# A change to a kernel

A Trainium2 kernel in raw Bass. Each change is traced through the code before it is run; then its result is given, and at the end why.

## The inputs

From the reference program:

~~~python
kernel_name = 'mk_xattn_ffn_d1_seqx_r8_72e220'
~~~

The reference program's inputs, by name, type and shape:

~~~text
x: float32 [64, 64, 128]
ctx_1024: float32 [64, 64, 128]
mask_BxS2_ff1: float32 [64, 64]
L0_xattn_wq: float32 [128, 128]
L0_xattn_wk: float32 [128, 128]
L0_xattn_wv: float32 [128, 128]
L0_xattn_ln_gamma: float32 [128]
L0_xattn_ln_beta: float32 [128]
L0_xattn_dense_w: float32 [128, 128]
L0_xattn_dense_b: float32 [128]
L0_ffn_ln1_g: float32 [128]
L0_ffn_ln1_b: float32 [128]
L0_ffn_ln2_g: float32 [128]
L0_ffn_ln2_b: float32 [128]
L0_ffn_Wq: float32 [128, 128]
L0_ffn_bq: float32 [128]
L0_ffn_Wk: float32 [128, 128]
L0_ffn_bk: float32 [128]
L0_ffn_Wv: float32 [128, 128]
L0_ffn_bv: float32 [128]
L0_ffn_Wp: float32 [128, 128]
L0_ffn_bp: float32 [128]
L0_ffn_gate_W: float32 [128, 8]
L0_ffn_gate_b: float32 [8]
L0_ffn_exp_W1: float32 [8, 128, 512]
L0_ffn_exp_b1: float32 [8, 512]
L0_ffn_exp_W2: float32 [8, 512, 128]
L0_ffn_exp_b2: float32 [8, 128]
~~~

## The kernel

This version passes the check below. Parts that the changes do not touch are left out, as marked.

~~~python
from contextlib import ExitStack
import concourse.bass as bass
from concourse import mybir
ALU = mybir.AluOpType
ACT = mybir.ActivationFunctionType
AX = mybir.AxisListType
F32 = mybir.dt.float32
F32R = mybir.dt.float32r
BF16 = mybir.dt.bfloat16
U32 = mybir.dt.uint32
I32 = mybir.dt.int32
P = 128
LANES = (0, 1)
# ... lines 14 to 17 left out
def xattn_attention_moe(nc: bass.Bass, a, out):
    B, S, D = a["x"].shape
    HEADS = 16
    HD = D // HEADS
    TILES = B * S // P
    T = 4
    N = T * P
    GROUPS = TILES // T
    E, _, H = a["L0_ffn_exp_W1"].shape
# ... lines 27 to 31 left out
    TOKENS = B * S
    ROW = D + 2
    BLOCKS = (2 * TOKENS + E * (P - 1)) // P
    SPARE = E * TOKENS
    RING = 8
# ... lines 37 to 44 left out
    with ExitStack() as ctx:
        def sb(name, shape, dt=F32):
            return ctx.enter_context(nc.sbuf_tensor(name, shape, dt))
        def lanes(name, shape, dt=F32):
            return [sb(f"{name}{u}", shape, dt) for u in LANES]
        def sems(names):
            return [ctx.enter_context(nc.semaphore(n)) for n in names.split()]
# ... lines 52 to 66 left out
        before = sb("before", [P, P], BF16)
        ones_bf = sb("ones_bf", [P, P], BF16)
        row0 = sb("row0", [P, T, 2])
        blank = sb("blank", [P, ROW])
        steps128 = sb("steps128", [1, T * GROUPS])
# ... lines 72 to 92 left out
        x_sb, c_sb = [place[0][:, u, :, :] for u in LANES], [place[0][:, 2 + u, :, :] for u in LANES]
# ... lines 94 to 96 left out
        zed, y = [place[3][:, u, :, :] for u in LANES], [place[3][:, 2 + u, :, :] for u in LANES]
# ... lines 98 to 137 left out
        acc = sb("acc", [P, GROUPS, T, D])
        send = lanes("send", [P, T, 2, ROW])
        slot_u = lanes("slot_u", [P, 2, T], U32)
        slot_f = sb("slot_f", [P, 2, T])
        rank = sb("rank", [P, T, E])
        picked = sb("picked", [P, T, E], BF16)
        seen = sb("seen", [P, E])
        seen_bf = sb("seen_bf", [P, E], BF16)
        added = sb("added", [P, E])
        full = sb("full", [1, E, T * GROUPS])
        n_blocks = sb("n_blocks", [1, E])
        part_sum = sb("part_sum", [1, E, E])
        last_block = sb("last_block", [1, E])
        jump = sb("jump", [1, E])
        past = sb("past", [1, BLOCKS, E])
        jumped = sb("jumped", [1, BLOCKS, E])
        block_e = sb("block_e", [1, BLOCKS])
        block_r = sb("block_r", [1, BLOCKS])
        expert_of = sb("expert_of", [1, BLOCKS], I32)
        row_of = sb("row_of", [1, BLOCKS], I32)
        w2 = sb("w2", [P, E, CH, D])
        b1 = sb("b1", [P, E, CH])
        b2 = sb("b2", [P, E, D])
        w1 = [sb(f"w1_{i}", [P, H]) for i in range(4)]
        rows = [sb(f"rows{i}", [P, ROW]) for i in range(RING)]
        hT = lanes("hT", [P, P])
        mid = lanes("mid", [P, CH, P])
        plain = lanes("plain", [P, D])
        back = [sb(f"back{i}", [P, D]) for i in range(4)]
        first = [places[:, i // 2, 2 * (i % 2) + j, :, :] for i in range(GROUPS) for j in range(2)]
        (w_loaded, cT_ps, em2_ok, emb_ok, xpb_ok, xn_ok, kf_ok, out_ok,
         stored, xT_ok, lg_ok, cT_ok, xT_ps, k_ps, qbd_ok, q_ps, vbd_ok, v_ps, qn_ok, qT_ps, kp_ok, vn_ok,
         ks_ps, vp_ok, qr_ok, kv_ps, kvz_ok, qp_ok, au_ps, att_ok, aT_ps, aT_ok, o_ps, h_ok, hT_ps, hT_ok,
         kf_ps, qf_ps, vf_ps, km0_ok, km_ok, s_ps, mx_ok, sm_ps, p_ok, pT_ps, pT_ok, y_ok, pv_ps, yT_ps, yT_ok,
# ... lines 172 to 178 stand in the diff
            "kv_ps kvz_ok qp_ok au_ps att_ok aT_ps aT_ok o_ps h_ok hT_ps hT_ok kf_ps qf_ps vf_ps km0_ok km_ok "
            "s_ps mx_ok sm_ps p_ok pT_ps pT_ok y_ok pv_ps yT_ps yT_ok f_ps a_ok aT2_ps h2T_ok lg_ps consts "
            "w_ready res_ok mid_ps y2_ps sq_ok o2_ok "
# ... lines 182 to 192 stand in the diff
        returned = sems(" ".join(f"returned{i}" for i in range(RING)))
        y_loaded = sems(" ".join(f"y_loaded{i}" for i in range(GROUPS)))
        def col(v):
            return v.rearrange("(p o) -> p o", o=1)
        def row(v):
            return v.rearrange("(o n) -> o n", o=1)
        def t4(ap):
            return ap.rearrange("p (t d) -> p t d", t=T)
        def over_d(ap):
            return ap.unsqueeze(2).broadcast_to([P, ap.shape[1], D])
        def over_t(ap):
            return ap.unsqueeze(1).broadcast_to([ap.shape[0], T, ap.shape[1]])
        def half(b):
            return slice(b * S, b * S + S)
        G1, B1, G2, B2, BQ, BK, GX, BX = (slice(i, i + 1) for i in range(8))
        weights = [
            (w_raw[:, 0, :], a["L0_xattn_wq"]), (w_raw[:, 1, :], a["L0_xattn_wk"]),
            (w_raw[:, 2, :], a["L0_xattn_wv"]), (w_raw[:, 3, :], a["L0_xattn_dense_w"]),
            (db_raw[:, :], row(a["L0_xattn_dense_b"])),
            (gamma_b[:, :], row(a["L0_xattn_ln_gamma"]).broadcast_to([P, D])),
            (beta_b[:, :], row(a["L0_xattn_ln_beta"]).broadcast_to([P, D])),
            (cols[:, GX], col(a["L0_xattn_ln_gamma"])), (cols[:, BX], col(a["L0_xattn_ln_beta"])),
            (wf[:, 0, :], a["L0_ffn_Wq"]), (wf[:, 1, :], a["L0_ffn_Wk"]), (wf[:, 2, :], a["L0_ffn_Wv"]),
            (wf[:, 3, :], a["L0_ffn_Wp"]), (gate_w[:, :], a["L0_ffn_gate_W"]),
            (bv_b[:, :], row(a["L0_ffn_bv"]).broadcast_to([P, D])),
            (bp_b[:, :], row(a["L0_ffn_bp"]).broadcast_to([P, D])),
            (cols[:, G1], col(a["L0_ffn_ln1_g"])), (cols[:, B1], col(a["L0_ffn_ln1_b"])),
            (cols[:, G2], col(a["L0_ffn_ln2_g"])), (cols[:, B2], col(a["L0_ffn_ln2_b"])),
            (cols[:, BQ], col(a["L0_ffn_bq"])), (cols[:, BK], col(a["L0_ffn_bk"])),
            (gb_row[:, :], row(a["L0_ffn_gate_b"])),
        ]
        def schedule(eng, opening, front, slot, finish):
            def beat(k, u):
                fixed = isinstance(k, int)
                nxt = None if fixed and k + 1 >= GROUPS else (k + 1, 1 - u)
                later = None if fixed and k + 2 >= GROUPS else (k + 2, u)
                prev = None if fixed and k < 1 else (k - 1, 1 - u)
                routed = None if fixed and k < 2 else (k - 2, u)
                for n in range(UNITS):
                    slot(n, (k, u), nxt, later, prev, routed)
            opening(0, 0)
            front(0, 0)
            opening(1, 1)
            beat(0, 0)
            beat(1, 1)
            with eng.Fori(0, GROUPS // 2 - 2) as r:
                beat(2 * r + 2, 0)
                beat(2 * r + 3, 1)
            for k in range(GROUPS - 2, GROUPS):
# ... lines 242 to 248 stand in the diff
        send_i = [send[u][:, :, :, D].bitcast(U32) for u in LANES]
        with nc.Block() as block:
            @block.sync
            def _(sp):
                for dst, src in weights:
                    sp.dma_start(dst, src).then_inc(w_loaded, 16)
                def load(u, group):
# ... lines 256 to 263 stand in the diff
                sp.dma_start(b2[:, :, :].rearrange("p e d -> p (e d)"),
                             a["L0_ffn_exp_b2"].rearrange("e d -> (e d)").rearrange("(o n) -> o n", o=1)
                             .broadcast_to([P, E * D])).then_inc(moe_loaded, 16)
                with sp.Fori(0, GROUPS // 2 - 1) as r:
                    for u in LANES:
                        k = 2 * r + u
                        sp.wait_ge(cT_ps, k + 1)
                        sp.wait_ge(em2_ok, k + 1)
                        sp.wait_ge(emb_ok, k + 1)
# ... lines 273 to 281 stand in the diff
                    place_of = sp.value_load(row_of[0:1, bass.ds(i, 1)], min_val=0, max_val=SPARE + (GROUPS - 1) * P)
                    if not (isinstance(i, int) and i < RING):
                        sp.wait_ge(returned[s], turn * 16)
                    sp.dma_start(rows[s][:, :], sorted_dram[bass.ds(place_of, P), :]).then_inc(row_loaded[s], 16)
                    if not (isinstance(i, int) and i < 4):
                        sp.wait_ge(mid_ps, 2 * i - 6)
                    sp.dma_start(w1[s % 4][:, :], a["L0_ffn_exp_W1"][bass.ds(expert, 1)].rearrange("o p h -> (o p) h"))\
                      .then_inc(w1_loaded[s % 4], 16)
                for i in range(RING):
                    load_block(i, i)
                with sp.Fori(1, BLOCKS // RING) as r:
                    for s in range(RING):
                        load_block(r * RING + s, s)
                for i in range(BLOCKS // RING * RING, BLOCKS):
                    load_block(i, i % RING)
                for s in range(RING):
                    sp.wait_ge(returned[s], ((BLOCKS - 1 - s) // RING + 1) * 16)
                for g in range(GROUPS):
                    for j in range(2):
                        sp.dma_start(first[2 * g + j], result_v[g][j]).then_inc(y_loaded[g], 16)
                for g in range(GROUPS):
                    sp.wait_ge(out_ok, g + 1)
                    sp.dma_start(out_v[g], acc[:, g, :, :]).then_inc(stored, 16)
                sp.wait_ge(stored, 16 * GROUPS)
            @block.tensor
            def _(pe):
                F0, F1, F2 = front_bank
                def per_tile(psum, lhsT, rhs):
                    for t in range(T):
                        last = pe.matmul(t4(psum[:, :])[:, t, :], lhsT[:, t * P:t * P + P], rhs, start=True, stop=True)
                    return last
# ... lines 313 to 395 left out
                def scores(k, u, n):
# ... lines 397 to 404 left out
                    pe.matmul(bank_n[:, :], ident_bf[:, :], causal[:, :].unsqueeze(1).broadcast_to([P, HG, S]),
# ... lines 406 to 408 left out
                def subtract_max(k, n):
                    pe.wait_ge(mx_ok, k * UNITS + (n + 1))
                    pe.matmul(score_bank[n % 2][:, :], neg_ident[:, :],
                              mx[:, n % 2, :].unsqueeze(2).broadcast_to([P, HG, S]),
# ... lines 413 to 431 left out
                def y_T(k, u):
                    pe.wait_ge(y_ok, (k + 1) * T)
                    opened = k + 3
                    pe.wait_ge(xT_ok, min(opened, GROUPS) if isinstance(k, int) else opened)
# ... lines 436 to 452 left out
                def ranks(k):
                    pe.wait_ge(picked_ok, k + 1)
                    pe.wait_ge(seen_ok, k + 1)
                    if not (isinstance(k, int) and k == 0):
                        pe.wait_ge(rank_ok, k)
# ... lines 458 to 462 left out
                    pe.matmul(rk, ones_bf[:, :], over_t(seen_bf[:, :]), start=False, stop=True,
                              skip_group_check=True).then_inc(rank_ps, 1)
# ... lines 465 to 480 left out
                def slot(n, unit, nxt, later, prev, routed):
# ... lines 482 to 489 left out
                    if routed and n == 2:
                        ranks(routed[0])
# ... lines 492 to 532 left out
                def finish(k, u):
# ... lines 534 to 539 left out
                    pe.wait_ge(seen_ok, k + 2)
# ... lines 541 to 546 left out
                def rows_T(i, s):
                    pe.wait_ge(row_loaded[s], ((i - s) // RING + 1) * 16)
                    if not (isinstance(i, int) and i < 2):
                        pe.wait_ge(rT_ok, i - 1)
                    pe.transpose(turned[s % 2][:, 0:P], rows[s][:, 0:D], ident[:, :]).then_inc(rT_ps, 1)
                def middle(i, s):
                    pe.wait_ge(rT_ok, i + 1)
                    pe.wait_ge(w1_loaded[s % 4], ((i - s % 4) // 4 + 1) * 16)
                    if not (isinstance(i, int) and i < 2):
                        pe.wait_ge(mid_ok, CH * (i - 1))
                    for c in range(CH):
                        last = pe.matmul(hidden[2 * (s % 2) + c // 2][:, c % 2 * P:c % 2 * P + P],
                                         w1[s % 4][:, c * P:c * P + P], hT[s % 2][:, :], start=True, stop=True)
                        if c % 2:
                            last.then_inc(mid_ps, 1)
                def output(i, s):
                    expert = pe.value_load(expert_of[0:1, bass.ds(i, 1)], min_val=0, max_val=E - 1)
                    if not (isinstance(i, int) and i < 2):
                        pe.wait_ge(y2_ok, i - 1)
                    for c in range(CH):
                        pe.wait_ge(mid_ok, CH * i + c + 1)
                        last = pe.matmul(result[s % 2][:, 0:D], mid[s % 2][:, c, :],
                                         w2[:, bass.ds(expert, 1), c, :].rearrange("p o d -> p (o d)"),
                                         start=c == 0, stop=c == CH - 1)
                    last.then_inc(y2_ps, 1)
                def block_of(i, s):
                    fixed = isinstance(i, int)
                    if not (fixed and i + 1 >= BLOCKS):
                        middle(i + 1, (s + 1) % RING)
                    if not (fixed and i + 2 >= BLOCKS):
# ... lines 577 to 583 stand in the diff
                for i in range(2):
                    block_of(i, i)
                with pe.Fori(0, (BLOCKS - 2) // RING) as r:
                    for s in range(RING):
                        block_of(r * RING + s + 2, (s + 2) % RING)
                for i in range((BLOCKS - 2) // RING * RING + 2, BLOCKS):
                    block_of(i, i % RING)
            @block.scalar
            def _(act):
                A = nc.scalar.activation
                F0, F1, F2 = front_bank
                def copy_cT(k):
                    act.wait_ge(cT_ps, k + 1)
                    if not (isinstance(k, int) and k == 0):
                        act.wait_ge(v_ps, k)
                    nc.scalar.copy(cT[:, :], end_bank[:, :]).then_inc(cT_ok, 1)
                def copy_xT(k):
                    act.wait_ge(xT_ps, k + 1)
                    if not (isinstance(k, int) and k == 0):
                        act.wait_ge(o_ps, k)
                    nc.scalar.copy(xnT[:, :], end_bank[:, :]).then_inc(xT_ok, 1)
                def squares(k):
                    for w, src, ready in ((1, F1, k_ps), (0, F2, q_ps), (2, F0, v_ps)):
                        act.wait_ge(ready, k + 1)
                        last = A(sq[:, w, :], src[:, :], ACT.Square)
                    last.then_inc(sq_ok, 1)
                def q_relu(k):
                    act.wait_ge(qT_ps, k + 1)
                    A(qp[:, :], F2[:, :], ACT.Relu, bias=cols[:, BX], scale=cols[:, GX]).then_inc(qr_ok, 1)
                def copy_aT(k):
# ... lines 614 to 648 left out
                def second_copy(k, u):
                    act.wait_ge(a_ok, k + 1)
                    nc.scalar.copy(send[u][:, :, 1, 0:D], send[u][:, :, 0, 0:D]).then_inc(copied_ok, 1)
# ... lines 652 to 664 left out
                def slot(n, unit, nxt, later, prev, routed):
                    k, u = unit
                    exp_scores(k, n)
                    if nxt and n == 3:
                        q_relu(nxt[0])
                    if nxt and n == 5:
                        copy_aT(nxt[0])
                    if later and n == 7:
                        copy_cT(later[0])
                    if prev and n == 0:
                        copy_yT(prev[0])
                    copy_pT(k, n)
                    if nxt:
                        if n == 0:
                            squares(nxt[0])
                        if n == 5:
                            square_o(nxt[0])
                    if prev:
                        if n == 5:
                            copy_h2T(prev[0])
                        if n == 6:
                            second_copy(*prev)
                        if n == 7:
                            exp_gap(prev[0])
                    if later and n == 7:
                        copy_xT(later[0])
                    if nxt and n == 7:
                        copy_hT(nxt[0])
                        keys(*nxt)
                def finish(k, u):
                    copy_yT(k)
# ... lines 696 to 706 stand in the diff
                hidden = (bank[2], bank[4], bank[5], bank[6])
                def gelu(i, s):
                    expert = act.value_load(expert_of[0:1, bass.ds(i, 1)], min_val=0, max_val=E - 1)
                    if not (isinstance(i, int) and i < 2):
                        act.wait_ge(y2_ps, i - 1)
                    for c in range(CH):
                        if c % 2 == 0:
                            act.wait_ge(mid_ps, 2 * i + c // 2 + 1)
# ... lines 715 to 721 stand in the diff
                    for s in range(2):
                        gelu(2 * r + s, s)
                for i in range(BLOCKS // 2 * 2, BLOCKS):
                    gelu(i, i % 2)
            @block.gpsimd
            def _(pool):
                G = nc.gpsimd
                steps = [0]
                def step(ins):
                    steps[0] += 1
                    ins.then_inc(setup, 1)
                    pool.wait_ge(setup, steps[0])
                def keep(ap, fill, compare, base, pattern, channel):
                    step(G.affine_select(out=ap, in_=ap, compare_op=compare, fill=fill, base=base,
                                         pattern=pattern, channel_multiplier=channel))
                step(G.memset(minus_half[:, :], -0.5))
                step(G.memset(ones_row[:, :], 1.0))
                step(G.memset(ones_col[:, :], 1.0))
                step(G.iota(iota8[:, :], pattern=[[1, E]], base=0, channel_multiplier=0,
                            allow_small_or_imprecise_dtypes=True))
                for c in (ident, ident_bf):
                    step(G.memset(c[:, :], 0.0))
                    keep(c[:, :], 1.0, ALU.not_equal, 0, [[-1, P]], 1)
                step(G.memset(blank[:, :], 0.0))
                G.iota(blank[:, D:D + 1].bitcast(I32), pattern=[[0, 1]], base=PAIRS, channel_multiplier=1)\
                 .then_inc(blank_ok, 1)
                for j in range(2):
                    step(G.iota(row0[:, :, j], pattern=[[1, T]], base=j * TOKENS, channel_multiplier=T,
                                allow_small_or_imprecise_dtypes=True))
                step(G.iota(region[:, :], pattern=[[TOKENS, E]], base=0, channel_multiplier=0,
                            allow_small_or_imprecise_dtypes=True))
                step(G.iota(steps128[:, :], pattern=[[P, T * GROUPS]], base=0, channel_multiplier=0,
                            allow_small_or_imprecise_dtypes=True))
                step(G.iota(block_i[:, :], pattern=[[1, BLOCKS]], base=0, channel_multiplier=0,
                            allow_small_or_imprecise_dtypes=True))
                step(G.memset(ones_bf[:, :], 1.0))
                step(G.memset(before[:, :], 1.0))
                keep(before[:, :], 0.0, ALU.is_gt, 0, [[1, P]], -1)
                step(G.memset(upto[:, :, :], 1.0))
                keep(upto[:, :, :], 0.0, ALU.is_ge, 0, [[1, E], [-1, E]], 0)
                step(G.memset(causal[:, :], 0.0))
                step(G.memset(batch2[:, :], 0.0))
                step(G.memset(head16[:, :], 1.0))
                step(G.memset(head8[:, :], 1.0))
                keep(head16[:, :], 0.0, ALU.is_ge, 0, [[-HD, HEADS]], 1)
                keep(head16[:, :], 0.0, ALU.is_ge, HD - 1, [[HD, HEADS]], -1)
                for b in range(BPT):
# ... lines 769 to 771 left out
                    step(G.memset(batch2[half(b), b:b + 1], 1.0))
                step(G.memset(kvz[:, :, :, :, :], 0.0))
# ... lines 774 to 788 left out
                    inv_sqrt(rs[:, :], ve[:, :], 3 * T).then_inc(qkv_rstd, 1)
                def values(k):
                    pool.wait_ge(vn_ok, k + 1)
                    pool.wait_ge(em2_ok, k + 1)
                    G.tensor_tensor(vp[:, :, :], vp[:, :, :], over_t(gamma_b[:, :]), ALU.mult).then_inc(value_step, 1)
                    pool.wait_ge(value_step, 2 * k + 1)
                    G.tensor_tensor(vp[:, :, :], vp[:, :, :], over_t(beta_b[:, :]), ALU.add).then_inc(value_step, 1)
                    pool.wait_ge(value_step, 2 * k + 2)
                    G.tensor_tensor(vp[:, :, :], vp[:, :, :], over_d(em2[:, :]), ALU.mult).then_inc(vp_ok, 1)
                def o_scale(k):
                    pool.wait_ge(oss_ok, k + 1)
                    inv_sqrt(rs[:, 0:T], ve[:, 0:T], T).then_inc(o_rstd, 1)
                def zh_scale(k):
                    pool.wait_ge(z_var, k + 1)
                    inv_sqrt(rs[:, 0:2 * T], ve[:, 0:2 * T], 2 * T).then_inc(z_rstd, 1)
                def z_bias(k, u):
                    pool.wait_ge(z_ok, k + 1)
                    G.tensor_tensor(zed[u][:, :, :], zed[u][:, :, :], over_t(bp_b[:, :]), ALU.add).then_inc(zb_ok, 1)
                def head_keys(k, u, n):
                    if n == 1:
                        pool.wait_ge(kf_ok, k + 1)
                    if not (isinstance(k, int) and k * UNITS + n < 2):
                        pool.wait_ge(s_ps, k * UNITS + (n - 1))
                    t = n // 2
                    G.tensor_tensor(km[n % 2][:, :, :],
                                    kb[u][:, n % 2, t * S:t * S + S].unsqueeze(1).broadcast_to([P, HG, S]),
                                    head8[:, :].unsqueeze(2).broadcast_to([P, HG, S]), ALU.mult).then_inc(km_ok, 1)
                def a_scale(k):
                    pool.wait_ge(a_var, k + 1)
                    inv_sqrt(e_rs[:, :], e_ve[:, :], T).then_inc(a_rstd, 1)
# ... lines 819 to 829 stand in the diff
                            in_=send[u][:, t, j // 2, :], in_offset=None).then_inc(scattered[u], 16)
                def opening(k, u):
                    x_scale(k)
                def front(k, u):
                    x_and_mask(k, u)
                    qkv_scale(k)
                    values(k)
                    o_scale(k)
                    zh_scale(k)
# ... lines 839 to 844 stand in the diff
                        a_scale(prev[0])
                        keep_residual(*prev)
                    if n == 0:
                        z_bias(k, u)
                    if later and n == 5:
                        x_scale(later[0])
                    if nxt:
                        if n == 0:
                            x_and_mask(*nxt)
                        if n == 1:
                            qkv_scale(nxt[0])
                        if n == 2:
                            values(nxt[0])
                    if n == 1:
                        head_keys(k, u, 4)
                    if n == 2:
                        head_keys(k, u, 5)
                    if nxt:
                        if n == 5:
                            o_scale(nxt[0])
                        if n == 6:
                            zh_scale(nxt[0])
                        if n == 7:
                            head_keys(*nxt, 1)
                    if routed and n >= 4:
                        scatter(*routed, n - 4)
# ... lines 871 to 878 stand in the diff
                def send_back(i, s):
                    pool.wait_ge(back_ok, i + 1)
                    G.indirect_dma_start(
                        out=result_dram, out_offset=bass.IndirectOffsetOnAxis(ap=rows[s][:, D:D + 1].bitcast(U32), axis=0),
                        in_=back[s % 4][:, :], in_offset=None, bounds_check=PAIRS - 1, oob_is_err=False).then_inc(returned[s], 16)
                for i in range(BLOCKS):
                    send_back(i, i % RING)
            @block.vector
            def _(dve):
                V = nc.vector
                F0, F1, F2 = front_bank
                def moments(src, st, out):
                    for t in range(T):
                        V.bn_stats(st[:, t, :], src[:, t, :])
                    dve.drain()
                    for t in range(T):
                        last = V.bn_aggr(out[:, t, :], st[:, t, :])
                    return last
                def normalize(dst, src, m, r):
                    for t in range(T):
                        last = V.tensor_scalar(dst[:, t, :], src[:, t, :], m[:, t, 0:1], r[:, t:t + 1],
                                               ALU.subtract, ALU.mult)
                    return last
                def x_moments(k, u):
                    dve.wait_ge(x_loaded[u], (k // 2 + 1) * 16)
                    moments(x_sb[u], stats, mv).then_inc(xs_b, 1)
                    dve.wait_ge(xs_b, k + 1)
                    V.tensor_scalar(x_ve[:, :], mv[:, :, 1], EPS_X, None, ALU.add).then_inc(x_var, 1)
                def x_normal(k, u):
                    dve.wait_ge(x_rstd, k + 1)
# ... lines 909 to 911 left out
                def mask_columns(k, u):
                    dve.wait_ge(m_loaded[u], (k // 2 + 1) * 16)
                    V.tensor_tensor(emb[:, :, :], em[u][:, :].unsqueeze(2).broadcast_to([P, T, BPT]),
                                    batch2[:, :].unsqueeze(1).broadcast_to([P, T, BPT]), ALU.mult).then_inc(emb_ok, 1)
# ... lines 916 to 936 left out
                def key_values(k):
                    dve.wait_ge(ks_ps, k + 1)
                    V.tensor_tensor(
                        kvz[:, :, :, HD, 0:HEADS].rearrange("p t b h -> p (t b) h"),
                        F0[:, 0:T * BPT].unsqueeze(2).broadcast_to([P, T * BPT, HEADS]),
                        head16[:, :].unsqueeze(1).broadcast_to([P, T * BPT, HEADS]), ALU.mult)
                    dve.wait_ge(kv_ps, k + 1)
                    for b in range(BPT):
                        last = V.tensor_tensor(
                            kvz[:, :, b, 0:HD, 0:HEADS].rearrange("p t d h -> p t h d"),
                            front_bank[1 + b][:, :].rearrange("p (t h d) -> p t h d", t=T, h=HEADS),
                            head16[:, :].unsqueeze(1).unsqueeze(3).broadcast_to([P, T, HEADS, HD]), ALU.mult)
                    last.then_inc(kvz_ok, 1)
                def divide(k):
# ... lines 951 to 956 left out
                    for part in range(2):
                        last = V.tensor_tensor(
                            att[:, part, :].rearrange("p (n e) -> p n e", e=HD),
                            front_bank[part][:, :].rearrange("p (e n) -> p n e", e=HD),
                            den[:, part, :].unsqueeze(2).broadcast_to([P, S, HD]), ALU.mult)
# ... lines 962 to 989 left out
                def unit0_keys(k, u):
# ... lines 991 to 993 left out
                    V.tensor_tensor(km[0][:, :, :], kb[u][:, 0, 0:S].unsqueeze(1).broadcast_to([P, HG, S]),
                                    head8[:, :].unsqueeze(2).broadcast_to([P, HG, S]), ALU.mult).then_inc(km0_ok, 1)
# ... lines 996 to 1004 left out
                def self_values(k, u):
                    dve.wait_ge(vf_ps, k + 1)
                    for odd in range(2):
                        for b in range(BPT):
                            last = V.tensor_tensor(
# ... lines 1010 to 1012 left out
                                .unsqueeze(1).broadcast_to([S, T, HG, HD]), ALU.add)
# ... lines 1014 to 1020 left out
                def attended(k, u, n):
# ... lines 1022 to 1026 left out
                    for b in range(BPT):
                        last = V.tensor_tensor(
                            y[u][half(b), t, :].rearrange("p (h o d) -> p h o d", h=HG, o=2), pv[half(b), :, b, :, 0:HD],
                            rden[half(b), :].rearrange("p (h o) -> p h o", o=2).unsqueeze(3)
                            .broadcast_to([S, HG, 2, HD]), ALU.mult)
# ... lines 1032 to 1061 left out
                def gates(k, u):
# ... lines 1063 to 1067 left out
                    for j in range(2):
                        last = V.tensor_tensor(hot[:, j, :, :], iota8[:, :].unsqueeze(1).broadcast_to([P, T, E]),
                                               topf[:, :, j:j + 1].broadcast_to([P, T, E]), ALU.is_equal)
# ... lines 1071 to 1074 left out
                    V.tensor_tensor(picked[:, :, :], hot[:, 0, :, :], hot[:, 1, :, :], ALU.add).then_inc(picked_ok, 1)
# ... lines 1076 to 1078 left out
                def slots(k, u):
                    dve.wait_ge(rank_ps, k + 1)
                    V.tensor_tensor(rank[:, :, :], pv_bank[:, 288:288 + T * E].rearrange("p (t e) -> p t e", t=T),
                                    over_t(region[:, :]), ALU.add).then_inc(rank_ok, 1)
                    V.tensor_reduce(added[:, :], picked[:, :, :].rearrange("p t e -> p e t"), AX.X, ALU.add).then_inc(slot_step, 1)
                    V.tensor_scalar(row0[:, :, :], row0[:, :, :], float(N), None, ALU.add)
                    dve.wait_ge(rank_ok, k + 1)
                    V.tensor_tensor(hot[:, :, :, :].rearrange("p j t e -> p j (t e)"),
                                    hot[:, :, :, :].rearrange("p j t e -> p j (t e)"),
                                    rank[:, :, :].rearrange("p t e -> p (t e)").unsqueeze(1).broadcast_to([P, 2, T * E]),
                                    ALU.mult).then_inc(slot_step, 1)
                    dve.wait_ge(slot_step, 4 * k + 2)
                    V.tensor_tensor(seen[:, :], seen[:, :], added[:, :], ALU.add).then_inc(slot_step, 1)
                    V.tensor_reduce(slot_f[:, :, :].rearrange("p j t -> p (j t)"),
                                    hot[:, :, :, :].rearrange("p j t e -> p (j t) e"), AX.X, ALU.add).then_inc(slot_step, 1)
                    dve.wait_ge(slot_step, 4 * k + 4)
                    V.tensor_copy(slot_u[u][:, :, :], slot_f[:, :, :]).then_inc(slot_ok, 1)
                    V.tensor_copy(seen_bf[:, :], seen[:, :]).then_inc(seen_ok, 1)
# ... lines 1097 to 1112 left out
                def slot(n, unit, nxt, later, prev, routed):
# ... lines 1114 to 1119 left out
                    if routed and n == 2:
                        dve.wait_ge(pv_ps, k * UNITS + n)
                        slots(*routed)
# ... lines 1123 to 1178 left out
                def block_table():
                    dve.wait_ge(count_ps, 1)
                    V.tensor_tensor(full[:, :, :], pv_bank[0:1, 320:320 + E].unsqueeze(2).broadcast_to([1, E, T * GROUPS]),
                                    steps128[:, :].unsqueeze(1).broadcast_to([1, E, T * GROUPS]), ALU.is_gt).then_inc(table, 1)
# ... lines 1183 to 1185 left out
                    V.tensor_tensor(part_sum[:, :, :], n_blocks[:, :].unsqueeze(1).broadcast_to([1, E, E]), upto[:, :, :],
# ... lines 1187 to 1191 left out
                    V.tensor_tensor(past[:, :, :], block_i[:, :].unsqueeze(2).broadcast_to([1, BLOCKS, E]),
                                    last_block[:, :].unsqueeze(1).broadcast_to([1, BLOCKS, E]), ALU.is_ge).then_inc(table, 1)
                    then(6)
                    V.tensor_reduce(block_e[:, :], past[:, :, :], AX.X, ALU.add).then_inc(table, 1)
                    V.tensor_tensor(jumped[:, :, :], past[:, :, :], jump[:, :].unsqueeze(1).broadcast_to([1, BLOCKS, E]),
# ... lines 1197 to 1204 left out
                V.memset(seen_bf[:, :], 0.0).then_inc(seen_ok, 1)
                V.memset(ones_r[:, :].bitcast(F32), 1.0)
                for u in LANES:
# ... lines 1208 to 1210 left out
                for u in LANES:
# ... lines 1212 to 1215 left out
                dve.wait_ge(consts, 1)
                V.tensor_reduce(w_sum[:, :], w_raw[:, :, :], AX.X, ALU.add)
                V.tensor_reduce(db_sum[:, :], db_raw[:, :], AX.X, ALU.add)
                V.tensor_scalar(neg_ident[:, :], ident[:, :], -1.0, None, ALU.mult).then_inc(centred, 1)
                dve.wait_ge(centred, 1)
                V.tensor_scalar(w_sum[:, :], w_sum[:, :], -1.0 / D, None, ALU.mult)
                V.tensor_scalar(db_sum[:, :], db_sum[:, :], -1.0 / D, None, ALU.mult).then_inc(centred, 1)
                dve.wait_ge(centred, 2)
                V.tensor_tensor(wx[:, :, :], w_raw[:, :, :], w_sum[:, :].unsqueeze(2).broadcast_to([P, 4, D]), ALU.add)
                V.tensor_scalar(db_row[:, :], db_raw[:, :], db_sum[:, :], None, ALU.add).then_inc(centred, 1)
                dve.wait_ge(centred, 3)
                V.tensor_copy(db_hi[:, :], db_row[:, :]).then_inc(centred, 1)
                dve.wait_ge(centred, 4)
                V.tensor_tensor(db_lo[:, :], db_row[:, :], db_hi[:, :].bitcast(F32), ALU.subtract).then_inc(w_ready, 1)
                schedule(dve, opening, front, slot, finish)
                block_table()
                turned, result = bank[0:2], (bank[3], bank[7])
                def turn(i, s):
                    dve.wait_ge(rT_ps, i + 1)
                    if not (isinstance(i, int) and i < 2):
                        dve.wait_ge(mid_ps, 2 * i - 2)
                    V.tensor_scalar(hT[s % 2][:, :], turned[s % 2][:, 0:P], cols[:, G2], cols[:, B2], ALU.mult, ALU.add)\
                        .then_inc(rT_ok, 1)
                def weigh(i, s):
                    expert = dve.value_load(expert_of[0:1, bass.ds(i, 1)], min_val=0, max_val=E - 1)
                    dve.wait_ge(y2_ps, i + 1)
                    V.tensor_tensor(plain[s % 2][:, :], result[s % 2][:, 0:D],
                                    b2[:, bass.ds(expert, 1), :].rearrange("p o d -> p (o d)"), ALU.add).then_inc(y2_ok, 1)
                    dve.wait_ge(y2_ok, i + 1)
                    if not (isinstance(i, int) and i < 4):
# ... lines 1246 to 1252 stand in the diff
                    turn(i + 2, i + 2)
                    weigh(i, i)
                for i in range(2, RING):
                    turn(i + 2, (i + 2) % RING)
                    weigh(i, i)
                with dve.Fori(1, (BLOCKS - 2) // RING) as r:
                    for s in range(RING):
                        turn(r * RING + s + 2, (s + 2) % RING)
                        weigh(r * RING + s, s)
                for i in range((BLOCKS - 2) // RING * RING, BLOCKS):
                    if i + 2 < BLOCKS:
                        turn(i + 2, (i + 2) % RING)
                    weigh(i, i % RING)
                for g in range(GROUPS):
                    dve.wait_ge(y_loaded[g], 32)
                    dve.wait_ge(res_ok, g + 1)
                    V.tensor_tensor(acc[:, g, :, :], acc[:, g, :, :], first[2 * g], ALU.add).then_inc(half_ok, 1)
                    dve.wait_ge(half_ok, g + 1)
                    V.tensor_tensor(acc[:, g, :, :], acc[:, g, :, :], first[2 * g + 1], ALU.add).then_inc(out_ok, 1)
_INS = ['x', 'ctx_1024', 'mask_BxS2_ff1', 'L0_xattn_wq', 'L0_xattn_wk', 'L0_xattn_wv', 'L0_xattn_ln_gamma',
        'L0_xattn_ln_beta', 'L0_xattn_dense_w', 'L0_xattn_dense_b', 'L0_ffn_ln1_g', 'L0_ffn_ln1_b', 'L0_ffn_ln2_g',
        'L0_ffn_ln2_b', 'L0_ffn_Wq', 'L0_ffn_bq', 'L0_ffn_Wk', 'L0_ffn_bk', 'L0_ffn_Wv', 'L0_ffn_bv', 'L0_ffn_Wp',
        'L0_ffn_bp', 'L0_ffn_gate_W', 'L0_ffn_gate_b', 'L0_ffn_exp_W1', 'L0_ffn_exp_b1', 'L0_ffn_exp_W2',
        'L0_ffn_exp_b2']
def kernel(**inputs):
    import numpy as _np
    import concourse.bacc as _bacc
    from concourse import mybir as _mybir
    from concourse.bass_utils import run_bass_kernel_spmd as _run
    nc = _bacc.Bacc("TRN2", target_bir_lowering=False, num_devices=1)
# ... lines 1283 to 1291 left out
~~~

## The check

Each version is built for the chip and then run in the instruction-level simulator with its race detector on. The run must end, and the outputs must be finite and agree with the reference within bounds. A version can fail by a data race, a semaphore race, a deadlock, NaN or inf, wrong values, a read of memory that it has not written, or a refusal by the build. The simulator fills memory that was never written with NaN and refuses most reads of bytes that still belong to an earlier tile. The race detector takes semaphore waits and drains, with what follows from them, as order. Queue order serves between TensorE's matmuls and transposes, except in the row-tile case below; on another engine it does not order a compute instruction's write after an earlier compute instruction's read, whatever the distance. It also counts as data races, when nothing orders them, two engines on one PSUM bank and 32-partition quadrant, reads included; two matmuls from different row tiles of one tiling mode into one bank and quadrant; and two Pool instructions in which different Q7 cores both read or both write the same 16 partitions, the cores being counted from each operand's start partition. A wait on an engine's compute instruction covers its earlier compute instructions. Most reads of SBUF or PSUM bytes last written under another tensor's name are refused, padding included.

## Change 1, to the kernel above

~~~diff
--- before.py
+++ after.py
@@ -172,7 +172,7 @@
          f_ps, a_ok, aT2_ps, h2T_ok, lg_ps, consts, w_ready, res_ok, mid_ps, y2_ps, sq_ok, o2_ok, dl_ok, e_ok, mid_ok, setup, x_var, x_rstd, x1_ok,
          ss_ok, qkv_rstd, value_step, oss_ok, o_rstd, z_var, z_rstd, z_ok, zb_ok, a_var, a_rstd, xa_ok, xs_b,
          sum_ok, kn_ok, key_step, den_step, osum_ok, og_ok, zs_b, kb0_ok, rden_ok, as_b, top_ok, topi_ok, gate_step, zeroed, centred,
-         picked_ok, copied_ok, rank_ps, rank_ok, slot_step, slot_ok, seen_ok, filled, blank_ok,
+         picked_ok, copied_ok, rank_ps, rank_ok, slot_step, slot_ok, seen_ok, blank_ok,
          count_ps, table, table_ok, moe_loaded, rT_ps, rT_ok, y2_ok, back_ok, half_ok) = sems(
             "w_loaded cT_ps em2_ok emb_ok xpb_ok xn_ok kf_ok out_ok stored "
             "xT_ok lg_ok cT_ok xT_ps k_ps qbd_ok q_ps vbd_ok v_ps qn_ok qT_ps kp_ok vn_ok ks_ps vp_ok qr_ok "
@@ -182,11 +182,12 @@
             "dl_ok e_ok mid_ok setup x_var x_rstd x1_ok ss_ok qkv_rstd value_step oss_ok o_rstd z_var z_rstd "
             "z_ok zb_ok a_var a_rstd xa_ok xs_b sum_ok kn_ok key_step den_step osum_ok og_ok zs_b kb0_ok "
             "rden_ok as_b top_ok topi_ok gate_step zeroed centred "
-            "picked_ok copied_ok rank_ps rank_ok slot_step slot_ok seen_ok filled blank_ok "
+            "picked_ok copied_ok rank_ps rank_ok slot_step slot_ok seen_ok blank_ok "
             "count_ps table table_ok moe_loaded rT_ps rT_ok y2_ok back_ok half_ok")
         c_loaded = sems("c_loaded0 c_loaded1")
         x_loaded = sems("x_loaded0 x_loaded1")
         m_loaded = sems("m_loaded0 m_loaded1")
+        filled = sems("filled0 filled1")
         scattered = sems("scattered0 scattered1")
         w1_loaded = sems("w1_loaded0 w1_loaded1 w1_loaded2 w1_loaded3")
         row_loaded = sems(" ".join(f"row_loaded{i}" for i in range(RING)))
@@ -242,7 +243,8 @@
                 beat(k, k % 2)
             finish(GROUPS - 1, 1)
         sorted_dram = nc.dram_tensor("sorted_rows", (SPARE + GROUPS * P, ROW), F32, kind="Internal").ap()
-        sorted_v = sorted_dram.rearrange("(m p) c -> p m c", p=P)
+        sorted_v = sorted_dram[0:SPARE, :].rearrange("(e g q p) c -> g p e q c", e=E, g=GROUPS, q=T)
+        spare_v = sorted_dram[SPARE:SPARE + GROUPS * P, :].rearrange("(m p) c -> p m c", p=P)
         result_dram = nc.dram_tensor("result_rows", (PAIRS, D), F32, kind="Internal").ap()
         result_v = result_dram.rearrange("(j g p t) d -> g j p t d", j=2, g=GROUPS, t=T)
         send_w = [send[u][:, :, :, D + 1] for u in LANES]
@@ -256,8 +258,16 @@
                     sp.dma_start(c_sb[u][:, :, :], ctx_v[group]).then_inc(c_loaded[u], 16)
                     sp.dma_start(x_sb[u][:, :, :], x_v[group]).then_inc(x_loaded[u], 16)
                     sp.dma_start(em[u][:, :], em_v[group], allow_slow_non_contiguous=True).then_inc(m_loaded[u], 16)
+                def fill(u, group):
+                    for e in range(E):
+                        sp.dma_start(sorted_v[group][:, e, :, :], blank[:, :].unsqueeze(1).broadcast_to([P, T, ROW]))\
+                          .then_inc(filled[u], 16)
                 for u in LANES:
                     load(u, u)
+                sp.wait_ge(blank_ok, 1)
+                for u in LANES:
+                    fill(u, u)
+                sp.dma_start(spare_v, blank[:, :].unsqueeze(1).broadcast_to([P, GROUPS, ROW])).then_inc(moe_loaded, 16)
                 for e in range(E):
                     sp.dma_start(w2[:, e, :, :], w2_v[e]).then_inc(moe_loaded, 16)
                     sp.dma_start(b1[:, e, :], b1_v[:, e, :], allow_slow_non_contiguous=True).then_inc(moe_loaded, 16)
@@ -273,9 +283,12 @@
                         sp.wait_ge(xpb_ok, k + 1)
                         sp.wait_ge(xn_ok, k + 1)
                         load(u, k + 2)
+                        sp.wait_ge(filled[u], (r + 1) * E * 16)
+                        fill(u, k + 2)
                 for u in LANES:
                     sp.wait_ge(scattered[u], GROUPS // 2 * 2 * T * 16)
                 sp.wait_ge(table_ok, 1)
+                sp.wait_ge(moe_loaded, (2 * E + 2) * 16)
                 def load_block(i, s):
                     turn, turn4 = (i - s) // RING, (i - s % 4) // 4
                     expert = sp.value_load(expert_of[0:1, bass.ds(i, 1)], min_val=0, max_val=E - 1)
@@ -577,7 +590,7 @@
                         rows_T(i + 2, (s + 2) % RING)
                     output(i, s)
                 pe.wait_ge(table_ok, 1)
-                pe.wait_ge(moe_loaded, (2 * E + 1) * 16)
+                pe.wait_ge(moe_loaded, (2 * E + 2) * 16)
                 rows_T(0, 0)
                 rows_T(1, 1)
                 middle(0, 0)
@@ -696,11 +709,6 @@
                     copy_h2T(k)
                     second_copy(k, u)
                     exp_gap(k)
-                act.wait_ge(blank_ok, 1)
-                for n in range(RING):
-                    step = (SPARE // P + GROUPS) // RING
-                    act.dma_start(sorted_v[:, n * step:n * step + step, :],
-                                  blank[:, :].unsqueeze(1).broadcast_to([P, step, ROW])).then_inc(filled, 16)
                 act.wait_ge(consts, 1)
                 act.wait_ge(w_ready, 1)
                 schedule(act, opening, front, slot, finish)
@@ -715,7 +723,7 @@
                         A(mid[s][:, c, :], hidden[2 * s + c // 2][:, c % 2 * P:c % 2 * P + P], ACT.Gelu,
                           bias=b1[:, bass.ds(expert, 1), c]).then_inc(mid_ok, 1)
                 act.wait_ge(table_ok, 1)
-                act.wait_ge(moe_loaded, (2 * E + 1) * 16)
+                act.wait_ge(moe_loaded, (2 * E + 2) * 16)
                 gelu(0, 0)
                 gelu(1, 1)
                 with act.Fori(1, BLOCKS // 2) as r:
@@ -819,11 +827,11 @@
                 def keep_residual(k, u):
                     pool.wait_ge(xa_ok, k + 1)
                     G.tensor_tensor(acc[:, k, :, :], x1[u][:, :, :], xa[:, :, :], ALU.add).then_inc(res_ok, 1)
+                def scatter_waits(k, u):
+                    pool.wait_ge(filled[u], ((k - u) // 2 + 1) * E * 16)
+                    pool.wait_ge(slot_ok, k + 1)
+                    pool.wait_ge(copied_ok, k + 1)
                 def scatter(k, u, j):
-                    if j == 0:
-                        pool.wait_ge(filled, RING * 16)
-                        pool.wait_ge(slot_ok, k + 1)
-                        pool.wait_ge(copied_ok, k + 1)
                     for t in range(T // 2 * (j % 2), T // 2 * (j % 2) + T // 2):
                         G.indirect_dma_start(
                             out=sorted_dram, out_offset=bass.IndirectOffsetOnAxis(ap=slot_u[u][:, j // 2, t:t + 1], axis=0),
@@ -839,6 +847,8 @@
                     head_keys(k, u, 1)
                 def slot(n, unit, nxt, later, prev, routed):
                     k, u = unit
+                    if routed and n == 4:
+                        scatter_waits(*routed)
                     for unit_n in {0: (2,), 1: (3,), 3: (6,), 4: (7,)}.get(n, ()):
                         head_keys(k, u, unit_n)
                     if prev and n == 3:
@@ -871,8 +881,10 @@
                 def finish(k, u):
                     a_scale(k)
                     keep_residual(k, u)
+                    scatter_waits(k - 1, 1 - u)
                     for j in range(4):
                         scatter(k - 1, 1 - u, j)
+                    scatter_waits(k, u)
                     for j in range(4):
                         scatter(k, u, j)
                 schedule(pool, opening, front, slot, finish)
@@ -1246,7 +1258,7 @@
                         dve.wait_ge(returned[(s + 4) % RING], ((i - 4) - (s + 4) % RING) // RING * 16 + 16)
                     V.tensor_scalar(back[s % 4][:, :], plain[s % 2][:, :], rows[s][:, D + 1:D + 2], None, ALU.mult)\
                         .then_inc(back_ok, 1)
-                dve.wait_ge(moe_loaded, (2 * E + 1) * 16)
+                dve.wait_ge(moe_loaded, (2 * E + 2) * 16)
                 turn(0, 0)
                 turn(1, 1)
                 for i in range(2):
~~~

### Trace

1. Hunks in order.
 - `filled` leaves the big semaphore list and returns as the pair `filled0 filled1`, one more semaphore in all.
 - `sorted_v` becomes a per-group view of rows 0 to SPARE; `spare_v` covers the last GROUPS*P rows.
 - SP gains `fill(u, group)`, E DMAs of `blank`. It also gains a `blank_ok` wait, two opening fills and the spare fill on `moe_loaded`.
 - The SP loop waits on `filled[u]` and fills group k+2; before the blocks SP waits for `moe_loaded`.
 - PE, ACT and DVE wait for `(2 * E + 2) * 16`.
 - ACT loses its `blank_ok` wait and RING fills.
 - Pool gains `scatter_waits`, called at the head of slot 4 and twice in `finish`.

2. Do the views cover the same rows? `SPARE = E * TOKENS`, and TOKENS = TILES*P = GROUPS*T*P. In `"(e g q p) c -> g p e q c"`, group g of expert e is rows e*TOKENS + 512g to e*TOKENS + 512g + 511. With g from 0 to GROUPS-1 and every e, rows 0 to SPARE-1 are covered once. `spare_v` is `(m p)` over GROUPS*P rows, shape [P, GROUPS, ROW], matching its broadcast source. `sorted_v[group][:, e, :, :]` is [P, T, ROW], matching `blank` broadcast over T. The SBUF partition is dim 0, and the step-0 dimension is in the source, where a repeat is allowed. The destination names each element once.

3. Is the fill legal with a loop value as the group? `load(u, k + 2)` already indexes `x_v[group]` with the same expression. The new part is a second, constant slice on the result, which only adds e*TOKENS*ROW to the offset. Each fill has 128 partitions outermost and few descriptors, far below 65,535 per engine.

4. Which rows can group k's scatter reach? The slot is `region` (e*TOKENS) plus a rank. The printed part of the rank is the count from `seen_bf`, summed over partitions by `ones_bf`, plus a within-group part whose matmuls are left out; `before` holds 1 strictly above the diagonal. A token picks an expert at most once if the two top experts differ. Before group k an expert has at most 512k tokens, so the rank is at most 512k+511. The reach is therefore fills 0 to k, never fill k+1 or later. Group 0 reaches rows 0..511 of a region, while fill 2 writes 1024..1535. A fill still in flight for a later group is disjoint from every scatter already issued.

5. Are fills 0 to k finished before scatter k? `pool.wait_ge(filled[u], ((k - u) // 2 + 1) * E * 16)`: k=0 waits filled0 >= 16E, fill 0. k=1 waits filled1 >= 16E, fill 1. k=2 waits filled0 >= 32E, fills 0 and 2; fill 1 was covered by Pool's wait for k=1. k=5 waits filled1 >= 48E, fills 1, 3 and 5, after k=4 covered 0, 2 and 4. In `finish`, GROUPS-2 waits filled0 and GROUPS-1 waits filled1, each at GROUPS/2 * 16E. SP issues one fill per lane at the opening and GROUPS/2 - 1 in the loop, so the totals agree. Other-parity coverage rests on waits executed earlier by Pool, not on DMA issue order.

6. Can a wait on `filled[u]` be met by different increments? The Trainium skill's DMA page warns that two DMAs sharing a semaphore can fill one another's count. Here the E fills of one group share it and are waited on only in full. The next group's fills on that lane come after `sp.wait_ge(filled[u], (r + 1) * E * 16)`. At r=0 this is 16E, all of group u; at r=1 it is 32E. When Pool waits for 32E, fill u+4 can be issued only once 32E is complete, so the threshold identifies a single set.

7. Does `moe_loaded` still add up? There are E loads each of `w2` and `b1`, one of `b2` and one spare fill: 2E+2. The printed waits on SP, PE, ACT and DVE all carry that total, and none uses a partial value. SP issues all of them before its loop, so its new wait cannot stand ahead of a producer.

8. Are the sorted rows ready for `load_block`? SP waits for both `scattered` totals. Pool issued the last scatters after waiting for the last fills, so those waits imply every fill. The spare rows are covered by the new SP `moe_loaded` wait, before `sorted_dram[bass.ds(place_of, P), :]` is read.

9. Is `blank` written before SP reads it? The memset is a `step`, waited for by Pool; the iota then writes column D and increments `blank_ok`. SP's `sp.wait_ge(blank_ok, 1)` covers both. The producer sits in Pool's setup, where the printed steps wait only on `setup`; some setup lines are left out. The removed ACT wait served the removed fills; what follows on ACT has `consts` and `w_ready`.

10. Can the earlier Pool waits deadlock? At unit k, slot 4, Pool now waits for `slot_ok` and `copied_ok` of k-2 before `head_keys(k, u, 7)`. DVE produces `slot_ok` for k-2 in slot 2 of unit k, after `pv_ps` of k*UNITS+2 and `rank_ps`. PE's `ranks` is in its slot 2. Keys for unit 6 were already issued at Pool slot 3; only unit 7's are behind the wait. Progress through slot 2 would need unit 7's keys only with a lookahead of five units. The two `km` buffers exclude that: keys 7 themselves wait for score unit 5. `copied_ok` for k-2 comes from ACT slot 6 of unit k-1. No printed cycle closes; some PE and DVE slot lines are left out.

11. Can SP starve Pool? Fill k+2 follows `cT_ps`, `em2_ok`, `emb_ok`, `xpb_ok` and `xn_ok` of group k, all opening or front work, and the completion of fill k. Pool needs fill k+2 only in unit k+4, by which time the inputs of k+2 must already be loaded. SP's loop itself waits on no scatter.

12. Do scatter's later parts lose protection? `scatter(j)` for j=0..3 runs in slots 4 to 7, all after `scatter_waits` at slot 4 of the same unit. Pool executes those waits in program order. In `finish` each set of four also follows its own call. The sources `send[u]` and `slot_u[u]` have the same lifetimes.

13. Weighing. Padding rows keep index PAIRS + p, which `bounds_check=PAIRS - 1` drops, so values should not change. The riskiest new access is the fill of group k+2 in flight beside scatters into the same DRAM tensor. Row disjointness closes one side and `pool.wait_ge(filled[u], ((k - u) // 2 + 1) * E * 16)` the other. The remaining doubt is a detector that counts a scatter as touching the whole tensor. The forecast is a pass.

Verdict before the run: it passes the check (chance of passing: 80 in 100).

### Result

The version passed the check. It also gave the right result on a Trainium2 chip.

## Why change 1 passed

A near version failed with a semaphore race:

~~~text
SemaphoreRace: Pool (I-5330) waits for semaphore $205 filled >= 1024, which can be met by SP (I-204) (incremented it to 912), SP (I-209) (incremented it to 928), SP (I-214) (incremented it to 944), SP (I-219) (incremented it to 960), SP (I-224) (incremented it to 976), SP (I-229) (incremented it to 992), SP (I-234) (incremented it to 1008), SP (I-239) (incremented it to 1024) and also by SP (I-209) (incremented it to 928), SP (I-214) (incremented it to 944), SP (I-219) (incremented it to 960), SP (I-224) (incremented it to 976), SP (I-229) (incremented it to 992), SP (I-234) (incremented it to 1008), SP (I-239) (incremented it to 1024), SP (I-242) (incremented it to 1040): on hardware the wa [cut]
~~~

From that version to this one (the hunks that bear on the fault; 6 others are left out):

~~~diff
--- before.py
+++ after.py
@@ -183,9 +183,10 @@
             "z_ok zb_ok a_var a_rstd xa_ok xs_b sum_ok kn_ok key_step den_step osum_ok og_ok zs_b kb0_ok "
             "rden_ok as_b top_ok topi_ok gate_step zeroed centred "
-            "picked_ok copied_ok rank_ps rank_ok slot_step slot_ok seen_ok filled blank_ok "
+            "picked_ok copied_ok rank_ps rank_ok slot_step slot_ok seen_ok blank_ok "
             "count_ps table table_ok moe_loaded rT_ps rT_ok y2_ok back_ok half_ok")
         c_loaded = sems("c_loaded0 c_loaded1")
         x_loaded = sems("x_loaded0 x_loaded1")
         m_loaded = sems("m_loaded0 m_loaded1")
+        filled = sems("filled0 filled1")
         scattered = sems("scattered0 scattered1")
         w1_loaded = sems("w1_loaded0 w1_loaded1 w1_loaded2 w1_loaded3")
@@ -258,13 +259,14 @@
                     sp.dma_start(x_sb[u][:, :, :], x_v[group]).then_inc(x_loaded[u], 16)
                     sp.dma_start(em[u][:, :], em_v[group], allow_slow_non_contiguous=True).then_inc(m_loaded[u], 16)
-                def fill(group):
+                def fill(u, group):
                     for e in range(E):
                         sp.dma_start(sorted_v[group][:, e, :, :], blank[:, :].unsqueeze(1).broadcast_to([P, T, ROW]))\
-                          .then_inc(filled, 16)
+                          .then_inc(filled[u], 16)
                 for u in LANES:
                     load(u, u)
                 sp.wait_ge(blank_ok, 1)
                 for u in LANES:
-                    fill(u)
+                    fill(u, u)
+                sp.dma_start(spare_v, blank[:, :].unsqueeze(1).broadcast_to([P, GROUPS, ROW])).then_inc(moe_loaded, 16)
                 for e in range(E):
                     sp.dma_start(w2[:, e, :, :], w2_v[e]).then_inc(moe_loaded, 16)
@@ -282,10 +284,10 @@
                         sp.wait_ge(xn_ok, k + 1)
                         load(u, k + 2)
-                        fill(k + 2)
-                sp.dma_start(spare_v, blank[:, :].unsqueeze(1).broadcast_to([P, GROUPS, ROW])).then_inc(filled, 16)
+                        sp.wait_ge(filled[u], (r + 1) * E * 16)
+                        fill(u, k + 2)
                 for u in LANES:
                     sp.wait_ge(scattered[u], GROUPS // 2 * 2 * T * 16)
                 sp.wait_ge(table_ok, 1)
-                sp.wait_ge(filled, (GROUPS * E + 1) * 16)
+                sp.wait_ge(moe_loaded, (2 * E + 2) * 16)
                 def load_block(i, s):
                     turn, turn4 = (i - s) // RING, (i - s % 4) // 4
@@ -826,9 +828,9 @@
                     pool.wait_ge(xa_ok, k + 1)
                     G.tensor_tensor(acc[:, k, :, :], x1[u][:, :, :], xa[:, :, :], ALU.add).then_inc(res_ok, 1)
+                def scatter_waits(k, u):
+                    pool.wait_ge(filled[u], ((k - u) // 2 + 1) * E * 16)
+                    pool.wait_ge(slot_ok, k + 1)
+                    pool.wait_ge(copied_ok, k + 1)
                 def scatter(k, u, j):
-                    if j == 0:
-                        pool.wait_ge(filled, (k + 1) * E * 16)
-                        pool.wait_ge(slot_ok, k + 1)
-                        pool.wait_ge(copied_ok, k + 1)
                     for t in range(T // 2 * (j % 2), T // 2 * (j % 2) + T // 2):
                         G.indirect_dma_start(
~~~

The weak place is a completion count shared by fills that are in flight together. Pool must know that one exact set of `E` DMAs has landed before it scatters over those rows.

Two lines keep this exact. `sp.wait_ge(filled[u], (r + 1) * E * 16)` stands before `fill(u, k + 2)`, so no later fill of a lane is in flight while Pool's threshold is unmet. The spare fill counts on `moe_loaded`, which is awaited only at its full total.

The near version had one `filled`, `fill(k + 2)` without a wait, and the spare fill on the same semaphore. Pool waited for `(k + 1) * E * 16`. The message's 1024 fits k = 7 with E = 8 (E inferred). It can be reached with I-204's 912 counted, or without I-204 and with I-242's 1040 instead. I-242 is likely the next DMA on that count, perhaps the spare fill. The message does not say which.

The rule is in the message and on the skill's DMA page: two DMAs in flight on one semaphore can fill one another's count, so an intermediate value does not name what landed.

The trace in hindsight. The forecast was right. Step 6 decided it: it names the warning about shared counts and closes it with `(r + 1) * E * 16`. At r = 0 that is 16E, and at r = 1 it is 32E before fill u+4, both as the code gives. Step 7's total of 2E+2 recounts as E for `w2`, E for `b1`, one `b2` and one spare.



Step 10 rested partly on left-out PE and DVE slot lines, step 9 on left-out setup lines, and step 4 on left-out rank matmuls and on two distinct experts per token. The pass settles for the simulator the deadlock doubt and step 13's doubt about a detector that counts a scatter as touching the whole tensor. The chip run gave the right result.

To carry over. When one bulk DMA fill is split into pieces awaited by rising thresholds, check for each threshold that no later DMA on the same semaphore can be issued before it is met. Count stray DMAs, such as a spare fill, on a semaphore awaited only at its full total.
